# A change to a kernel

A Trainium2 kernel in raw Bass. Each change is traced through the code before it is run; then its result is given, and at the end why.

## The inputs

From the reference program:

~~~python
kernel_name = 'mk_decoder_preln_d2_seqx_r8_85d0f6'
~~~

The reference program's inputs, by name, type and shape:

~~~text
x: float32 [4, 256, 256]
ctx_512: float32 [4, 256, 64]
mask_SxS2_bk1: bool [256, 256]
mask_BxS2_bf0: bool [4, 256]
L0_attn_Wq: float32 [3, 256, 256]
L0_attn_Wk: float32 [3, 256, 256]
L0_attn_Wv: float32 [3, 256, 256]
L0_attn_fc_w: float32 [256, 256]
L0_attn_fc_b: float32 [256]
L0_xattn_W_k: float32 [64, 64]
L0_xattn_b_k: float32 [64]
L0_xattn_ln_gamma: float32 [256]
L0_xattn_ln_beta: float32 [256]
L0_ffn_W_up: float32 [16, 448, 256]
L0_ffn_W_gate: float32 [16, 448, 256]
L0_ffn_W_down: float32 [16, 256, 448]
L0_ffn_gate_inp: float32 [16, 256]
L1_attn_Wq: float32 [256, 256]
L1_attn_Wk: float32 [256, 256]
L1_attn_Wv: float32 [256, 256]
L1_attn_Wb: float32 [256, 16]
L1_attn_bb: float32 [16]
L1_attn_Wo: float32 [256, 256]
L1_xattn_Wq: float32 [64, 64]
L1_xattn_bq: float32 [64]
L1_xattn_Wk: float32 [64, 64]
L1_xattn_bk: float32 [64]
L1_ffn_gate_w: float32 [256, 64]
L1_ffn_gate_proj: float32 [64, 256, 96]
L1_ffn_up_proj: float32 [64, 256, 96]
L1_ffn_down_proj: float32 [64, 96, 256]
~~~

## The kernel

This version passes the check below. Parts that the changes do not touch are left out, as marked.

~~~python
from contextlib import ExitStack
import numpy as np
import concourse.bass as bass
from concourse import mybir
F32 = mybir.dt.float32
F32R = mybir.dt.float32r
BF16 = mybir.dt.bfloat16
F16 = mybir.dt.float16
I32 = mybir.dt.int32
U8 = mybir.dt.uint8
ALU = mybir.AluOpType
ACT = mybir.ActivationFunctionType
AX = mybir.AxisListType
P = 128
B, S, C = 4, 256, 256
TOKENS = B * S
TILES = TOKENS // P
TPB = S // P
KC = C // P
# ... lines 20 to 46 left out
    def link(instruction):
        count[0] += 1
        instruction.then_inc(semaphore, 1)
        engine.wait_ge(semaphore, count[0])
# ... lines 51 to 55 left out
        link(dve.scalar_tensor_tensor(out=t, in0=out, scalar=-0.5, in1=out, op0=ALU.mult, op1=ALU.mult))
        link(dve.tensor_tensor(t, t, v, ALU.mult))
        link(dve.scalar_tensor_tensor(out=out, in0=t, scalar=1.5, in1=out, op0=ALU.add, op1=ALU.mult))
def split_matmul(pe, out, stationary, moving, start, stop):
    for n, (a, b) in enumerate(PASSES):
        last = pe.matmul(out, stationary[a], moving[b], start=start and n == 0, stop=stop and n == 2,
                         skip_group_check=True)
    return last
def prologue(nc, k, io, norm):
    sem = lambda name: stage_semaphore(nc, k, name)
    with ExitStack() as own:
        tmp = lambda name, shape, dt: own.enter_context(nc.sbuf_tensor(name, shape, dt))
# ... lines 68 to 78 left out
        ones_set, product, high_out, low_out = sem("ones_set"), sem("pro_product"), sem("pro_high"), sem("pro_low")
        KVT, KV, QX, KX, M_, G_ = range(6)
# ... lines 81 to 83 left out
        with nc.Block() as block:
            @block.sync
            def _(sp):
                sp.dma_start(ctx_t[0:DC, :], io["ctx_t"]).then_inc(loaded_ctx, 16)
                for tile, w, bias in ((wkv, io["x0_wt"], io["x0_b"]), (wqx, io["x1_wqt"], io["x1_bq"]),
                                      (wkx, io["x1_wkt"], io["x1_bk"])):
                    sp.dma_start(tile[0:DC, :], w).then_inc(loaded_ctx, 16)
                    sp.dma_start(tile[DC:DC + 1, :], bias.rearrange("(a n) -> a n", a=1)).then_inc(loaded_ctx, 16)
# ... lines 92 to 97 left out
            def _(pool):
                pool.memset(k.ident[:], 0.0).then_inc(ident_set, 1)
# ... lines 100 to 103 left out
            def _(pe):
                pe.wait_ge(loaded_ctx, 16 * 7)
                pe.wait_ge(ones_set, 1)
                for n, (kind, i) in enumerate(jobs):
                    bank = k.ps[:, n % 8, :]
# ... lines 109 to 123 left out
                    else:
                        for e in range(KC):
                            for d in range(KC):
                                left = (wq if kind == M_ else wv)[:, i, d, e * P:(e + 1) * P]
# ... lines 128 to 135 left out
            def _(act):
                for n, (kind, i) in enumerate(jobs):
                    bank = k.ps[:, n % 8, :]
                    act.wait_ge(product, n + 1)
                    if kind in (KVT, QX, KX):
                        out = {KVT: k.kv_t, QX: q_x, KX: k_x}[kind]
                        act.activation(out[:, i * 512:(i + 1) * 512], bank[0:DC, :], ACT.Copy).then_inc(high_out, 1)
                    elif kind == KV:
                        act.activation(k.kv[:].rearrange("p t d -> p (t d)"), bank, ACT.Copy).then_inc(high_out, 1)
# ... lines 145 to 152 left out
            def _(dve):
                dve.memset(k.one[:], 1.0)
                dve.memset(ctx_t[DC:DC + 1, :], 1.0).then_inc(ones_set, 1)
# ... lines 156 to 174 left out
        sem = lambda what: stage_semaphore(nc, k, f"{name}_{what}")
        self.k = k
        self.stats, self.step, self.normed = sem("stats"), sem("step"), sem("normed")
# ... lines 178 to 181 left out
        link = make_link(dve, self.step)
# ... lines 183 to 219 left out
class Router:
    def __init__(self, nc, k, name, weights, experts):
        self.k, self.weights, self.experts = k, weights, experts
    def multiply(self, pe, norm):
        k, gate_w = self.k, self.weights.gate_w
        pe.wait_ge(self.weights.gate_in, 16)
        for t in range(TILES):
            pe.wait_ge(norm.high_out, t + 1)
            for c in range(KC):
                last = pe.matmul(k.ps[:, 6, t * self.experts:(t + 1) * self.experts],
                                 k.xt_whole[:, c, t * P:(t + 1) * P], gate_w[:, c, :], start=c == 0, stop=c == KC - 1,
                                 skip_group_check=True)
# ... lines 232 to 264 left out
def attention0(nc, k, io):
    sem = lambda what: stage_semaphore(nc, k, f"a0_{what}")
    with ExitStack() as own:
        tmp = lambda name, shape, dt: own.enter_context(nc.sbuf_tensor(name, shape, dt))
# ... lines 269 to 273 left out
        nmax = tmp("a0_nmax", [P, 2, TPB], F32)
        den = tmp("a0_den", [P, 2, TPB], F32)
        rden = tmp("a0_rden", [P, 2, TPB], F32)
# ... lines 277 to 280 left out
        valued, v_done, summed, added, step = sem("valued"), sem("v_done"), sem("summed"), sem("added"), sem("step")
        y_jobs = [(h, m, half) for h in range(AH) for m in range(KC) for half in range(2)]
        its = [(b, h) for b in range(B) for h in range(AH)]
        with nc.Block() as block:
            @block.sync
            def _(sp):
                sp.dma_start(fcb[:], io["a0_fcb"].rearrange("(a n) -> a n", a=1).broadcast_to([P, C])).then_inc(bias_in, 16)
# ... lines 288 to 294 left out
            def _(pe):
# ... lines 296 to 304 left out
                def attend(n):
# ... lines 306 to 308 left out
                    if h == 0 and b >= 2:
                        pe.wait_ge(added, b - 1)
# ... lines 311 to 345 left out
            def _(act):
# ... lines 347 to 350 left out
                for n, (b, h) in enumerate(its):
# ... lines 352 to 355 left out
                    for m in range(TPB):
                        last = act.activation(e32[:, n % 2, m, :], k.ps[:, 4 + n % 2, m * S:(m + 1) * S], ACT.Exp,
                                              bias=nmax[:, n % 2, m:m + 1], accum_out=den[:, n % 2, m:m + 1])
# ... lines 359 to 362 left out
                    act.activation(e[0][:, n % 2, :, :], e32[:, n % 2, :, :], ACT.Copy).then_inc(e_high, 1)
            @block.vector
            def _(dve):
# ... lines 366 to 371 left out
                def add(b):
# ... lines 373 to 376 left out
                    dve.tensor_tensor(xb, k.ps[:, b % 2, :].rearrange("p (t c) -> p t c", t=TPB), xb, ALU.add)\
                       .then_inc(added, 1)
# ... lines 379 to 406 left out
def cross0(nc, k, io, weights):
    sem = lambda what: stage_semaphore(nc, k, f"x0_{what}")
    with ExitStack() as own:
        tmp = lambda name, shape, dt: own.enter_context(nc.sbuf_tensor(name, shape, dt))
# ... lines 411 to 415 left out
        nmax = tmp("x0_nmax", [P, TILES], F32)
        den = tmp("x0_den", [P, TILES], F32)
        rden = tmp("x0_rden", [P, TILES], F32)
        loaded, mid_product, mid_out = sem("loaded"), sem("mid_product"), sem("mid_out")
        sim_product, stats, step, ready, exped, added = (sem("sim_product"), sem("stats"), sem("step"), sem("ready"),
                                                         sem("exped"), sem("added"))
        scaled, scores_product, scores_out = sem("scaled"), sem("scores_product"), sem("scores_out")
        scale = float(C) ** -0.5
        with nc.Block() as block:
            @block.sync
            def _(sp):
                for tile, row in ((gamma, io["x0_gamma"]), (beta, io["x0_beta"])):
                    sp.dma_start(tile[:], row.rearrange("(a n) -> a n", a=1).broadcast_to([P, S])).then_inc(loaded, 16)
# ... lines 429 to 456 left out
            def _(act):
# ... lines 458 to 461 left out
                for b in range(B):
                    act.wait_ge(scores_product, b + 1)
                    act.activation(scores_x[:, b * TPB:(b + 1) * TPB, :].rearrange("p t s -> p (t s)"), k.ps[:, b, :],
                                   ACT.Copy, scale=float(DC) ** -0.5).then_inc(scores_out, 1)
                for t in range(TILES):
                    act.wait_ge(ready, t + 1)
                    act.activation(sim[:, t, :], sim[:, t, :], ACT.Exp, bias=nmax[:, t:t + 1],
                                   accum_out=den[:, t:t + 1]).then_inc(exped, 1)
            @block.vector
            def _(dve):
# ... lines 472 to 484 left out
                for t in range(TILES):
                    dve.scalar_tensor_tensor(out=sim[:, t, :], in0=k.ps[:, 4 + t // TPB, (t % TPB) * S:(t % TPB + 1) * S],
                                             scalar=k.ln_mv[:, t, 0:1], in1=gamma[:], op0=ALU.subtract, op1=ALU.mult)\
                        .then_inc(scaled, 1)
                for t in range(TILES):
                    dve.wait_ge(scaled, t + 1)
                    link(dve.scalar_tensor_tensor(out=sim[:, t, :], in0=sim[:, t, :], scalar=k.ln_rstd[:, t:t + 1],
                                                  in1=beta[:], op0=ALU.mult, op1=ALU.add))
                    dve.tensor_reduce(nmax[:, t:t + 1], sim[:, t, :], AX.X, ALU.max, negate=True).then_inc(ready, 1)
                for t in range(TILES):
                    dve.wait_ge(exped, t + 1)
                    link(dve.reciprocal(rden[:, t:t + 1], den[:, t:t + 1]))
                    dve.scalar_tensor_tensor(out=k.x[:, t, :], in0=sim[:, t, :], scalar=rden[:, t:t + 1],
                                             in1=k.x[:, t, :], op0=ALU.mult, op1=ALU.add).then_inc(added, 1)
                dve.wait_ge(added, TILES)
def top_weights(dve, link, k, logits, r, chosen, width, top, wait_exp, signal_exp):
    for t in range(TILES):
        last = dve.max(r.top8[:, t, :], logits[:, t, 0:width])
# ... lines 503 to 510 left out
        last = dve.match_replace(chosen[:, t, :], r.top8[:, t, :], logits[:, t, :], -r.least)
# ... lines 512 to 525 left out
SLOTS = P
# ... lines 527 to 529 left out
ROW = C + E0
# ... lines 531 to 536 left out
class Experts0Tables:
    def __init__(self, nc, k, io, own):
        sem = lambda what: stage_semaphore(nc, k, f"e0_{what}")
        tmp = lambda name, shape, dt: own.enter_context(nc.sbuf_tensor(f"e0_{name}", shape, dt))
        self.k, self.gate = k, io["e0_router"]
        self.gate_w = tmp("gate_w", [P, KC, E0], F32)
        self.before = tmp("before", [P, P], BF16)
        self.ones = tmp("ones", [P, P], BF16)
# ... lines 545 to 556 left out
        self.rows = nc.dram_tensor("e0_rows", (TOKENS + SLOTS, ROW), F32, kind="Internal").ap()
# ... lines 558 to 575 left out
        down, at = self.sources[2][pair], 2 * KC * H0
        sp.dma_start(self.w[:, ring, at:at + H0T * C], down[:, H0T * C * j:H0T * C * (j + 1)]).then_inc(weights_in, 16)
        sp.dma_start(self.w[0:H0R, ring, at + H0T * C:], down[H0R * j:H0R * (j + 1), 2 * H0T * C:]).then_inc(weights_in, 16)
    def prepare(self, pool):
# ... lines 580 to 582 left out
        pool.memset(self.ones[:], 1.0).then_inc(const_set, 1)
# ... lines 584 to 604 left out
    def write_rows(self, sp, norm):
        k = self.k
        sp.wait_ge(self.const_set, 14)
        sp.dma_start(self.rows[TOKENS:TOKENS + SLOTS, :], self.zero[:]).then_inc(self.rows_out, 16)
# ... lines 609 to 611 left out
        sp.dma_start(self.rows[0:TOKENS, 0:C].rearrange("(t p) c -> p t c", p=P), k.xn[:]).then_inc(self.rows_out, 16)
        sp.wait_ge(self.rows_out, 16 * 2)
        sp.wait_ge(self.total_out, 16 * 2)
def experts0(nc, k, io, tables):
    sem = lambda what: stage_semaphore(nc, k, f"e0_{what}")
    with ExitStack() as own:
        tmp = lambda name, shape, dt: own.enter_context(nc.sbuf_tensor(f"e0_{name}", shape, dt))
        routed, w, weights_in = tables.routed, tables.w, tables.weights_in
        PADDED = E0 + 8 - TOP0
        logits = tmp("logits", [P, TILES, PADDED], F32)
        left = tmp("left", [P, TILES, PADDED], F32)
# ... lines 623 to 650 left out
        step, shifted, exped, w_ready = sem("step"), sem("shifted"), sem("exped"), sem("w_ready")
# ... lines 652 to 657 left out
        down_done, scaled = sem("down_done"), sem("scaled")
        scattered = k.ctx.enter_context(nc.semaphore("e0_scattered"))
        with nc.Block() as block:
# ... lines 661 to 683 left out
            def _(pool):
# ... lines 685 to 692 left out
                def scatter(b):
                    pool.wait_ge(scaled, b + 1)
# ... lines 695 to 707 left out
            def _(pe):
                pe.wait_ge(counted, 1)
                flat = chosen[:].rearrange("p t e -> p (t e)")
# ... lines 711 to 755 left out
                def down(b):
                    pe.wait_ge(ht_out, b + 1)
                    if b >= 1:
                        pe.wait_ge(scaled, b)
# ... lines 760 to 783 left out
            def _(act):
# ... lines 785 to 797 left out
                def scale(b):
# ... lines 799 to 802 left out
                    act.activation(y[:, b % 2, :], k.ps[:, 4, 0:C], ACT.Copy, scale=wcol[:, b:b + 1])\
                       .then_inc(scaled, 1)
# ... lines 805 to 814 left out
            def _(dve):
# ... lines 816 to 830 left out
                dve.tensor_tensor(chosen[:], left[:, :, 0:E0], logits[:, :, 0:E0], ALU.not_equal).then_inc(counted, 1)
# ... lines 832 to 886 left out
                def weigh(b):
# ... lines 888 to 890 left out
                    dve.scalar_tensor_tensor(out=picked_w[:, b % 2, :], in0=xg[:, b % XGRING, C:ROW], scalar=1.0,
                                             in1=own_col[:, b, :], op0=ALU.mult, op1=ALU.mult,
                                             accum_out=wcol[:, b:b + 1]).then_inc(weighed, 1)
# ... lines 894 to 908 left out
HN, HD = 16, 16
BLOCK = 32
SLOT = 64
# ... lines 912 to 916 left out
LQ, LK, RK = range(3)
KK, QK = range(2)
def attention1(nc, k, io):
    sem = lambda what: stage_semaphore(nc, k, f"a1_{what}")
    with ExitStack() as own:
        tmp = lambda name, shape, dt: own.enter_context(nc.sbuf_tensor(f"a1_{name}", shape, dt))
        NW = 2 * HN * HD
        VB = HN * HD + HN
        lt = [tmp(f"lt{j}", [P, 3, GROUPS, S], F32R) for j in range(2)]
        vq = tmp("vq", [P, P // BLOCK, TILES, HN // 4, HD], F32)
        et_qk = [tmp(f"et1{j}", [P, HN, E1COLS], F32) for j in range(2)]
        third = lambda j, n: et_qk[j][:].rearrange("p h c -> p (h c)")[:, n * TILES * HN * HD:(n + 1) * TILES * HN * HD]
# ... lines 929 to 934 left out
        dqk = nc.dram_tensor("a1_dqk", (2, HD, HN // 2, 2, 2, S), F32, kind="Internal").ap()
        def spread_slots(sp, b):
            for m in range(3):
                for a, part in enumerate((0, 1, 0) if m == RK else (0, 0, 1)):
                    for i in range(2):
                        first = SLOT * i + HD * a
                        rows = turned[b][part][:, min(m, 1), i, :] if b < B - 1 else dqk[part, :, :, min(m, 1), i, :]
                        sp.dma_start(lt[b % 2][first:first + HD, m, :, :].bitcast(F32), rows).then_inc(slots_in[b % 2], 16)
# ... lines 943 to 947 left out
        done_step, scored, maxed, exped = sem("step"), sem("scored"), sem("maxed"), sem("exped")
        d_step, d_done = sem("d_step"), sem("d_done")
        e_turned, et_out, s_ready, s_turn, s_in = (sem("e_turned"), sem("et_out"), sem("s_ready"), sem("s_turn"),
                                                   sem("s_in"))
        de_out, blk_in, inverted, dy_out = sem("de_out"), sem("blk_in"), sem("inverted"), sem("dy_out")
# ... lines 953 to 962 stand in the diff
        nothing = tmp("nothing", [P, 1], BF16)
        inv_pad = tmp("inv", [P, BLOCK + 1, BLOCK], F32)
        inv = inv_pad[:, 0:BLOCK, :]
        eye = tmp("eye", [P, BLOCK // 2, BLOCK // 2], F32)
        with ExitStack() as first:
# ... lines 968 to 971 left out
            tables = ft("tables", [P, TPB, 2, HD], F32)
            bb = ft("bb", [P, HN], F32)
            qk = ft("qk", [P, 2, 2, 2, HD, HN // 2], F32)
            ra = ft("ra", [P, 2, 2 * HN, HD], F32)
            rb = ft("rb", [P, 2, 2 * HN, HD], F32)
            def fetch(sp, norm):
# ... lines 978 to 983 left out
                sp.dma_start(bb[:], io["a1_bb"].rearrange("(a n) -> a n", a=1).broadcast_to([P, HN])).then_inc(w_in, 16)
                sp.dma_start(wo[:], io["a1_wo"].rearrange("(k p) n -> p k n", p=P)).then_inc(w_in, 16)
            def convert(act):
                act.wait_ge(w_in, 16 * 7)
                act.activation(w[0][:], w32[:], ACT.Copy).then_inc(w_split, 1)
            def prepare(pool, norm):
                pool.memset(identb[:], 0.0).then_inc(const_set, 1)
                pool.memset(mask[KK][:], 0.0).then_inc(const_set, 1)
                pool.memset(mask[QK][:], 0.0).then_inc(const_set, 1)
# ... lines 993 to 999 left out
                for kind, op in ((KK, ALU.is_gt), (QK, ALU.is_ge)):
# ... lines 1001 to 1012 left out
            with nc.Block() as block:
# ... lines 1014 to 1027 left out
                def _(pe):
                    def project_tile(t):
# ... lines 1030 to 1032 left out
                        for at, n, bank in ((0, NW, 0), (NW, VB, 1)):
                            for c in range(KC):
                                last = split_matmul(pe, k.ps[:, 2 * (t % 3) + bank, 0:n],
# ... lines 1036 to 1038 left out
                    def turn_tile(t):
# ... lines 1040 to 1042 left out
                        for x in range(2):
                            for i in range(2):
                                last = pe.transpose(k.ps[:, 6 + t % 2, (2 * x + i) * P:(2 * x + i + 1) * P],
                                                    qk[:, t % 2, x, i, :, :].rearrange("p d g -> p (d g)"), k.ident[:])
# ... lines 1047 to 1054 left out
                def _(act):
                    def high(t):
                        act.wait_ge(qk_turned, t + 1)
                        act.activation(turned[t // TPB][0][:, :, :, t % TPB * P:(t % TPB + 1) * P].rearrange("p x i s -> p (x i) s").bitcast(F32R),
                                       k.ps[:, 6 + t % 2, :].rearrange("p (a s) -> p a s", a=4), ACT.Copy).then_inc(high_out, 1)
                    for t in range(TILES):
                        act.wait_ge(projected, t + 1)
                        act.activation(v[:, t, :, :, :], k.ps[:, 2 * (t % 3) + 1, 0:HN * HD].rearrange("p (i g d) -> p g i d", g=4, d=HD),
                                       ACT.Copy)
                        act.activation(beta[:, t, :], k.ps[:, 2 * (t % 3) + 1, HN * HD:VB], ACT.Copy).then_inc(v_out, 1)
# ... lines 1065 to 1068 left out
                def _(dve):
# ... lines 1070 to 1074 left out
                    for t in range(TILES):
                        x = k.ps[:, 2 * (t % 3), :].rearrange("p (h d) -> p h d", d=HD)
                        table = lambda n, a, z: tables[:, t % TPB, n:n + 1, a:z].broadcast_to([P, 2 * HN, z - a])
# ... lines 1078 to 1080 left out
                        dve.tensor_tensor(ra[:, t % 2, :, :], x, table(0, 0, HD), ALU.mult)
# ... lines 1082 to 1084 left out
                        if t >= 1:
                            low(t - 1)
                    low(TILES - 1)
                    dve.wait_ge(v_out, TILES)
# ... lines 1089 to 1095 stand in the diff
        e = tmp("e", [P, 2, 2, E1COLS], F32)
        dg = tmp("dg", [P, 4, HN // 4, TPB, BLOCK], F32)
        blk_pad = tmp("blk", [P, BLOCK + 1, BLOCK], F32)
        blk = blk_pad[:, 0:BLOCK, :]
        prod = tmp("prod", [P, BLOCK * BLOCK], F32)
        d_prod = tmp("d_prod", [P, BLOCK * BLOCK // 8], F32)
        u = tmp("u", [P, TPB, HN // 2, 4 * HD], F32)
        u_of = lambda t, h: u[:, t, h // 2, 3 * HD * (h % 2):3 * HD * (h % 2) + HD]
        u_padded = lambda t, h: u[:, t, h // 2, 2 * HD * (h % 2):2 * HD * (h % 2) + 2 * HD]
# ... lines 1105 to 1107 left out
        rhs = tmp("rhs", [P, HN // 4, HD], F32)
        ot = tmp("ot", [P, KC, S], F32)
# ... lines 1110 to 1120 left out
        HB = BLOCK // 2
        W_AT = 3 * HB * HB
        STEPS = [("W", 0, 3), ("W", 3, 6), ("W", 6, 9), ("W", 9, 13), ("W", 13, 16)]
        STEPS += [("Y", 0, 6), ("Y", 6, 10), ("Y", 10, 13), ("Y", 13, 16)]
        FACTORS, TURN_S, S_IN = 9, 9, 10
        HALVES = {13: range(0, 4), 14: range(4, 8), 15: range(8, 12), 16: range(12, 15)}
# ... lines 1127 to 1133 stand in the diff
        def due(step, at):
            b, rest = divmod(step - at, PAIRS1)
            return b if rest == 0 and 0 <= b < B else -1
        def events(step, table):
            return [(due(step, at), table[at]) for at in table if due(step, at) >= 0]
# ... lines 1139 to 1141 left out
        def invert_diagonal(engine, link, terms, j):
            if j == 0:
                return engine.tensor_tensor(inv_d[:, :, :, 0:HB], eye[:].rearrange("p (o c) r -> p o c r", o=1).broadcast_to([P, 2, HB, HB]),
# ... lines 1145 to 1148 left out
            link(engine.tensor_tensor(terms, inv_d[:, :, 0:j, j:j + 1].broadcast_to([P, 2, j, n]),
                                      l_d[:, :, j + 1:HB, j:j + 1].rearrange("p g i o -> p g o i").broadcast_to([P, 2, j, n]), ALU.mult))
            return engine.tensor_tensor(below, below, terms, ALU.subtract)
        with nc.Block() as block:
# ... lines 1153 to 1158 stand in the diff
                    pool.wait_ge(exped, at + 1)
                    if n == 0 and b >= 1:
                        pool.wait_ge(de_out, 16 * 4 * b)
                    for q in range(P // BLOCK):
                        for t in range(TPB):
                            col = (2 * P if t else 0) + BLOCK * q
                            rows = slice(BLOCK * q, BLOCK * (q + 1))
                            pool.tensor_copy(dg[rows, head % 4:head % 4 + 2, head // 4, t, :], e[rows, at % 2, :, col:col + BLOCK])\
                                .then_inc(diag_out, 1)
                for b in range(B):
# ... lines 1169 to 1172 left out
                    pool.tensor_tensor(blk, blk, s_of_block(b).rearrange("p (r o) -> p r o", o=1).broadcast_to([P, BLOCK, BLOCK]),
                                       ALU.mult).then_inc(scaled, 1)
                    if b == B - 1:
                        continue
                    pool.wait_ge(scaled, b + 1)
# ... lines 1178 to 1187 left out
            def _(sp):
                def blocks_out(b):
                    sp.wait_ge(diag_out, 8 * (HN // 2) * (b + 1))
# ... lines 1191 to 1226 left out
            def _(pe):
                def scores(b, n):
                    at, kind, head = pair_of(b, n)
# ... lines 1230 to 1233 left out
                    left, right = lt[b % 2][:, LK if kind == KK else LQ, :, :], lt[b % 2][:, RK, :, :]
                    for i in range(2):
                        g, rows = (head + i) // 2, slice(SLOT * i, SLOT * i + 3 * HD)
                        bank = k.ps[:, 2 * (at % 2) + i, :]
                        pe.matmul(bank[:, 0:P], left[rows, g, 0:P], right[rows, g, 0:P], start=True, stop=False,
                                  skip_group_check=True)
                        pe.matmul(bank[:, P:E1COLS], left[rows, g, P:S], right[rows, g, 0:S], start=False, stop=False,
                                  skip_group_check=True)
                    for i in range(2):
                        bank = k.ps[:, 2 * (at % 2) + i, :]
                        pe.matmul(bank[:, 0:E1COLS], identb[:], nothing[:].broadcast_to([P, E1COLS]), start=False, stop=False,
                                  skip_group_check=True)
                        for col in (0, 2 * P):
                            last = pe.matmul(bank[:, col:col + P], identb[:], mask[kind][:], start=False, stop=True,
                                             skip_group_check=True)
                    last.then_inc(scored, 1)
                def turn_e(b, n):
                    at, kind, head = pair_of(b, n)
                    pe.wait_ge(exped, at + 1)
                    for i in range(2):
# ... lines 1254 to 1256 left out
                        for g in range(3):
                            last = pe.transpose(k.ps[:, 4 + i, g * P:(g + 1) * P],
                                                e[:, at % 2, i, g * P:(g + 1) * P], k.ident[:])
                        last.then_inc(e_turned, 1)
                def turn_s(b):
                    pe.wait_ge(s_ready, b + 1)
                    if b >= 2:
                        pe.wait_ge(added, b - 1)
# ... lines 1265 to 1267 left out
                    for q in range(P // BLOCK):
                        rows = slice(BLOCK * q, BLOCK * (q + 1))
                        pe.matmul(k.ps[rows, 7, 0:BLOCK], s.rearrange("p g i t -> p (g i t)"), k.ident[:, rows], start=True,
                                  stop=True, skip_group_check=True)
                    for q in range(P // BLOCK):
                        for g in range(4):
                            n = HN // 4 * TPB
                            last = pe.matmul(k.ps[BLOCK * g:BLOCK * (g + 1), 7, BLOCK + n * q:BLOCK + n * (q + 1)],
                                             k.ident[:, BLOCK * q:BLOCK * (q + 1)], s[:, g, :, :].rearrange("p i t -> p (i t)"),
                                             start=True, stop=True, skip_group_check=True)
                    last.then_inc(s_turn, 1)
                def solve_rest(b, s, part):
# ... lines 1280 to 1283 left out
                    a, sums = et[KK][b % 2], k.ps[:, bank_of(part), 0:HN // 4 * HD].rearrange("p (i d) -> p i d", d=HD)
                    if t == 1:
                        for h in heads_of(b, part):
                            last = pe.matmul(sums[quarter(h), h // 4, :], a[:, h, P + BLOCK * q:P + BLOCK * (q + 1)], u_of(0, h),
                                             start=h // 4 == heads_of(b, part)[0] // 4, stop=q == 0,
                                             skip_group_check=True)
                    if q > 0:
                        col = (2 * P if t else 0) + BLOCK * q
                        for h in heads_of(b, part):
                            last = pe.matmul(sums[quarter(h), h // 4, :], a[0:BLOCK * q, h, col:col + BLOCK],
                                             u_of(t, h)[0:BLOCK * q, :], start=t == 0, stop=True, skip_group_check=True)
                    last.then_inc(r_product, done_by(b))
                def solve_block(b, s, part):
                    q = s % 4
                    rows = slice(BLOCK * q, BLOCK * (q + 1))
                    if s == 0 and part == 0:
                        if b == 0:
                            pe.wait_ge(v_in, 16 * 16)
                        pe.wait_ge(xt_in[b % 2], 16 * 4 * (b // 2 + 1))
                        pe.wait_ge(et_out, 2 * PAIRS1 * b + (HN if b < B - 1 else 2 * HN))
# ... lines 1304 to 1310 stand in the diff
                        right = rhs[quarter(h), h // 4, :] if s else vq[quarter(h), 0, TPB * b, h // 4, :]
                        last = pe.matmul(k.ps[quarter(h), bank_of(part), 256 + h // 4 * HD:256 + (h // 4 + 1) * HD],
                                         xt[b % 2][quarter(h), h // 4, s, :], right, start=True, stop=True,
                                         skip_group_check=True)
# ... lines 1315 to 1320 stand in the diff
                            pe.wait_ge(s_in, b + 2)
                    a = et[QK][b % 2]
# ... lines 1323 to 1341 stand in the diff
                        for c in range(KC):
                            last = pe.matmul(k.ps[:, 7, t * C:(t + 1) * C], ot[:, c, t * P:(t + 1) * P], wo[:, c, :],
                                             start=c == 0, stop=c == KC - 1, skip_group_check=True)
                    last.then_inc(wo_product, 1)
                pe.wait_ge(const_set, 13)
                for step in range(LAST):
                    rows = events(step, SOLVE)
                    if due(step, PROJECT) >= 0:
                        project(due(step, PROJECT))
                    if step < PAIRS:
                        scores(step // PAIRS1, step % PAIRS1)
                    for b, row in rows:
                        for part in parts(b):
                            solve_rest(b, row, part)
                    if 1 <= step <= PAIRS:
                        turn_e((step - 1) // PAIRS1, (step - 1) % PAIRS1)
                    for b, row in rows:
                        for part in parts(b):
# ... lines 1360 to 1367 stand in the diff
            def _(act):
                def exps(b, n):
                    at, kind, head = pair_of(b, n)
                    act.wait_ge(maxed, 2 * (at + 1))
                    if at >= 2:
                        act.wait_ge(e_turned, 2 * (at - 1))
                        if (at - 2) % PAIRS1 < HN // 2:
                            last_b, last_n = (at - 2) // PAIRS1, (at - 2) % PAIRS1
                            act.wait_ge(diag_out, 8 * (HN // 2 * last_b + last_n + 1))
# ... lines 1377 to 1385 stand in the diff
                    if b >= 2 and n == 0:
                        act.wait_ge(r_product, 14 * (b - 1))
                    if b >= 2 and n == HN // 2:
                        act.wait_ge(o_product, b - 1)
# ... lines 1390 to 1394 left out
                        act.wait_ge(slots_in[0], 16 * 18 * 2)
                    for i in range(2):
                        act.wait_ge(e_turned, 2 * at + i + 1)
# ... lines 1398 to 1407 stand in the diff
                        out_e((step - 1) // PAIRS1, (step - 1) % PAIRS1)
            @block.vector
            def _(dve):
                link = make_link(dve, done_step)
                dve.wait_ge(u_zeroed, 1)
                def maxima(b, n):
                    at, kind, head = pair_of(b, n)
                    dve.wait_ge(scored, at + 1)
                    pair = k.ps[:, 2 * (at % 2):2 * (at % 2) + 2, :]
                    for t, cols in ((0, slice(0, P)), (1, slice(P, E1COLS))):
                        dve.tensor_reduce(nmax[:, kind, head:head + 2, t], pair[:, :, cols], AX.X, ALU.max, negate=True)\
# ... lines 1419 to 1425 stand in the diff
                    link(dve.tensor_tensor(s, s, not_first[:].rearrange("p (a t) -> p a t", a=1).broadcast_to([P, HN, TPB]),
                                           ALU.mult))
                    if b >= 2:
# ... lines 1429 to 1431 left out
                def bring_s(b):
                    dve.wait_ge(s_turn, b + 1)
                    if b >= 2:
                        dve.wait_ge(scaled, b - 1)
# ... lines 1436 to 1438 left out
                def invert(b, steps):
                    for kind, a, z in steps:
# ... lines 1441 to 1443 left out
                        if kind == "W":
                            terms = prod[:, 0:n * HB * (HB - a)].rearrange("p (c j k) -> p c j k", c=n, j=HB)
                            left = inv[:, a:z, a:HB].rearrange("p c (o k) -> p c o k", o=1).broadcast_to([P, n, HB, HB - a])
                            right = blk[:, HB:BLOCK, a:HB].rearrange("p (o j) k -> p o j k", o=1)\
                                .broadcast_to([P, n, HB, HB - a])
                            to, negate = wt[:, a:z, :], False
                        else:
                            terms = prod[:, 0:HB * n * z].rearrange("p (c i j) -> p c i j", c=HB, i=n)
                            left = wt[:, :, 0:z].rearrange("p c (o j) -> p c o j", o=1).broadcast_to([P, HB, n, z])
                            right = inv[:, HB:HB + z, HB + a:HB + z].rearrange("p (o j) i -> p o i j", o=1)\
                                .broadcast_to([P, HB, n, z])
                            to, negate = inv[:, 0:HB, HB + a:HB + z], True
                        link(dve.tensor_tensor(terms, left, right, ALU.mult))
# ... lines 1457 to 1461 left out
                def invert_halves(b, columns):
                    for j in columns:
                        if j == 0:
                            dve.wait_ge(scaled, b + 1)
                            dve.wait_ge(dy_out, 16 * b)
                        link(invert_diagonal(dve, link, prod, j))
                def right_side(b, s, part):
# ... lines 1469 to 1476 left out
                    f = share(b)[:, s % 4, some, s // 4:s // 4 + 1].broadcast_to([P, len(heads_of(b, part)) // 4, HD])
                    link(dve.tensor_tensor(rhs[:, some, :],
                                           k.ps[:, bank_of(part), 0:HN // 4 * HD].rearrange("p (i d) -> p i d", d=HD)[:, some, :],
# ... lines 1480 to 1482 left out
                def out_u(b, s, part):
                    t, q = s // 4, s % 4
                    rows = slice(BLOCK * q, BLOCK * (q + 1))
                    dve.wait_ge(u_product, solved(b, s + 1, part))
                    first, n = heads_of(b, part)[0] // 4, len(heads_of(b, part)) // 4
                    for g in range(4):
                        to = u[rows, t, :, :].rearrange("p (i a) c -> p i a c", a=2)\
                            [:, first:first + n, g // 2, 3 * HD * (g % 2):3 * HD * (g % 2) + HD]
                        last = dve.tensor_copy(to, k.ps[BLOCK * g:BLOCK * (g + 1), bank_of(part),
# ... lines 1492 to 1510 stand in the diff
                    xb = k.x[:, TPB * b:TPB * (b + 1), :]
                    dve.tensor_tensor(xb, k.ps[:, 7, :].rearrange("p (t c) -> p t c", t=TPB), xb, ALU.add).then_inc(added, 1)
                for step in range(LAST):
# ... lines 1514 to 1520 left out
                            right_side(b, row, part)
                    for b, columns in events(step, HALVES):
                        if b == B - 1:
# ... lines 1524 to 1531 stand in the diff
                        add(due(step, ADD))
                    if due(step, FACTORS) >= 0:
                        factors(due(step, FACTORS))
                    if due(step, S_IN) >= 0:
                        bring_s(due(step, S_IN))
def cross1(nc, k, io, weights):
    sem = lambda what: stage_semaphore(nc, k, f"x1_{what}")
    with ExitStack() as own:
        tmp = lambda name, shape, dt: own.enter_context(nc.sbuf_tensor(f"x1_{name}", shape, dt))
# ... lines 1541 to 1546 left out
        nmax = tmp("nmax", [P, TILES], F32)
        den = tmp("den", [P, TILES], F32)
        loaded, step, ready, exped, mask_set = sem("loaded"), sem("step"), sem("ready"), sem("exped"), sem("mask_set")
        mask_in, mask_cast = sem("mask_in"), sem("mask_cast")
        far = lambda t: k.ps[:, t // TPB, (t % TPB) * S:(t % TPB + 1) * S]
        def fetch(sp, norm):
            sp.dma_start(query_mask[:], io["x1_mask"].rearrange("(t p) s -> p t s", p=P)).then_inc(mask_in, 16)
            sp.dma_start(key_mask[:], io["x1_pad"].rearrange("(a b) s -> a b s", a=1).broadcast_to([P, B, S]))\
# ... lines 1555 to 1557 left out
        def convert(act):
            act.activation(identb[:], k.ident[:], ACT.Copy).then_inc(mask_cast, 1)
            act.wait_ge(mask_in, 32)
            act.activation(query_far[:], query_mask[:], ACT.Copy, scale=MASKED).then_inc(mask_cast, 1)
            act.activation(key_far[:], key_mask[:], ACT.Copy, scale=MASKED).then_inc(mask_cast, 1)
        layernorm(nc, k, "ln4", fetch, weights.prepare, convert, split=False, turned=False)
        with nc.Block() as block:
            @block.tensor
            def _(pe):
                pe.wait_ge(mask_cast, 3)
                for b in range(B):
                    for t in range(TPB * b, TPB * (b + 1)):
                        pe.matmul(far(t), identb[:], query_far[:, t % TPB, :], start=True, stop=False, skip_group_check=True)
                        last = pe.matmul(far(t), identb[:], key_far[:, b, :], start=False, stop=True, skip_group_check=True)
                    last.then_inc(mask_set, 1)
            @block.scalar
            def _(act):
                for t in range(TILES):
                    act.wait_ge(ready, t // TPB + 1)
                    act.activation(scores[:, t, :], scores[:, t, :], ACT.Exp, bias=nmax[:, t:t + 1]).then_inc(exped, 1)
                weights.spread_out(act)
            @block.vector
            def _(dve):
                link = make_link(dve, step)
                dve.wait_ge(loaded, 16)
                for b in range(B):
# ... lines 1584 to 1588 left out
                    dve.tensor_reduce(nmax[:, tiles], scores[:, tiles, :], AX.X, ALU.max, negate=True).then_inc(ready, 1)
# ... lines 1590 to 1601 left out
class Experts1Weights:
    def __init__(self, nc, k, io, own):
        sem = lambda what: stage_semaphore(nc, k, f"e1_{what}")
        tmp = lambda name, shape, dt: own.enter_context(nc.sbuf_tensor(f"e1_{name}", shape, dt))
# ... lines 1606 to 1628 left out
    def prepare(self, pool, norm):
        pool.tensor_tensor(self.pattern[:], self.k.ident[:, 0:E1], self.k.ident[:, E1:P], ALU.add).then_inc(self.pattern_set, 1)
# ... lines 1631 to 1636 left out
    def convert(self, act):
        act.sem_inc(self.cast_done, RING)
        for j in range(RING):
            act.wait_ge(self.weights_in[j], 16)
            act.activation(self.w[:, j, :], self.staged[:, j, :], ACT.Copy).then_inc(self.cast_done, 1)
    def finish(self, act, norm):
        act.wait_ge(norm.high_out, TILES)
        act.activation(self.xb[:], self.x_whole[:], ACT.Copy).then_inc(self.x_cast, 1)
def experts1(nc, k, io, out, weights):
    sem = lambda what: stage_semaphore(nc, k, f"e1_{what}")
    with ExitStack() as own:
        tmp = lambda name, shape, dt: own.enter_context(nc.sbuf_tensor(f"e1_{name}", shape, dt))
# ... lines 1649 to 1661 left out
        step, shifted, exped = sem("step"), sem("shifted"), sem("exped")
# ... lines 1663 to 1668 left out
        with nc.Block() as block:
# ... lines 1670 to 1730 left out
            def _(act):
# ... lines 1732 to 1735 left out
                for n in range(2):
                    act.activation(w_turned[:, n * 512:(n + 1) * 512], k.ps[:, 1 + n, :], ACT.Copy).then_inc(w_out, 1)
# ... lines 1738 to 1745 left out
                for t in range(TILES):
                    act.activation(ob[:, t, :], k.ps[:, 4 + t // 2, (t % 2) * C:(t % 2 + 1) * C], ACT.Copy).then_inc(ob_out, 1)
# ... lines 1748 to 1782 left out
        k.ps = ctx.enter_context(nc.psum_tensor("ps", [P, 8, 512], F32))
        k.x = sb("x", [P, TILES, C], F32)
        k.ident = sb("ident", [P, P], F32)
        k.one = sb("one", [P, 1], F32)
# ... lines 1787 to 1822 left out
def expert_pairs(w, down=False):
    pairs = w.reshape(PAIRS, 2, H0, C)
    rows = np.concatenate([pairs[:, 0, 0:384], pairs[:, 1, 0:384], pairs[:, 0, 384:], pairs[:, 1, 384:]], axis=1)
# ... lines 1826 to 1861 left out
def kernel(**inputs):
# ... lines 1863 to 1866 left out
    io = {
        name: nc.dram_tensor(f"in_{name}", a.shape, mybir.dt.from_np(a.dtype), kind="ExternalInput").ap()
# ... lines 1869 to 1873 left out
~~~

## The check

Each version is built for the chip and then run in the instruction-level simulator with its race detector on. The run must end, and the outputs must be finite and agree with the reference within bounds. A version can fail by a data race, a semaphore race, a deadlock, NaN or inf, wrong values, a read of memory that it has not written, or a refusal by the build. The simulator fills memory that was never written with NaN and refuses most reads of bytes that still belong to an earlier tile. The race detector takes semaphore waits and drains, with what follows from them, as order. Queue order serves between TensorE's matmuls and transposes, except in the row-tile case below; on another engine it does not order a compute instruction's write after an earlier compute instruction's read, whatever the distance. It also counts as data races, when nothing orders them, two engines on one PSUM bank and 32-partition quadrant, reads included; two matmuls from different row tiles of one tiling mode into one bank and quadrant; and two Pool instructions in which different Q7 cores both read or both write the same 16 partitions, the cores being counted from each operand's start partition. A wait on an engine's compute instruction covers its earlier compute instructions. Most reads of SBUF or PSUM bytes last written under another tensor's name are refused, padding included.

## Change 1, to the kernel above

~~~diff
--- before.py
+++ after.py
@@ -953,10 +953,9 @@
         xt_in = [sem("xt_in0"), sem("xt_in1")]
         v_in = sem("v_in")
         r_product, r_ready, u_product, u_out = sem("r_product"), sem("r_ready"), sem("u_product"), sem("u_out")
-        o_product, o_ready, den_ready, den_turned, den_out, wo_product, added = (
-            sem("o_product"), sem("o_ready"), sem("den_ready"), sem("den_turned"), sem("den_out"), sem("wo_product"),
-            sem("added"))
-        diag_out, scaled, u_zeroed = sem("diag_out"), sem("scaled"), sem("u_zeroed")
+        o_product, o_ready, den_ready, wo_product, added = (
+            sem("o_product"), sem("o_ready"), sem("den_ready"), sem("wo_product"), sem("added"))
+        diag_out, scaled, u_zeroed, ones_set = sem("diag_out"), sem("scaled"), sem("u_zeroed"), sem("ones_set")
         identb = tmp("identb", [P, P], BF16)
         mask = [tmp(f"mask{kind}", [P, P], BF16) for kind in range(2)]
         not_first = tmp("not_first", [P, TPB], F32)
@@ -1089,7 +1088,8 @@
                     dve.tensor_tensor(beta[:], beta[:], bb[:].rearrange("p (a h) -> p a h", a=1).broadcast_to([P, TILES, HN]),
                                       ALU.add)
         nmax = tmp("nmax", [P, 2, HN, TPB], F32)
-        den = tmp("den", [P, 2, 2, HN, TPB], F32)
+        den = tmp("den", [P, 2, HN, TPB], F32)
+        one_of_two = tmp("one_of_two", [P, 4 * HD], F32)
         rden = tmp("rden", [P, HN, TPB], F32)
         srow = tmp("srow", [P, B, HN, TPB], F32)
         s_rows = tmp("s_rows", [P, 2, BLOCK + P // BLOCK * HN // 4 * TPB], F32)
@@ -1127,7 +1127,7 @@
         REST = {17: STEPS[0:1], 18: STEPS[1:2], 19: STEPS[2:3] + STEPS[4:5], 20: STEPS[3:4], 21: STEPS[5:6], 22: STEPS[6:7],
                 23: STEPS[7:8], 24: STEPS[8:9]}
         SOLVE = {27 + s: s for s in range(BLOCKS1)}
-        INVERT_DEN, TURN_DEN, OUT_DEN, WEIGH_O, PROJECT, ADD = 35, 36, 37, 40, 41, 41
+        WEIGH_O, PROJECT, ADD = 40, 41, 41
         ATTEND = {35: range(0, 3), 36: range(3, 6), 37: range(6, 9), 38: range(9, 12), 39: range(12, 16)}
         PAIRS = PAIRS1 * B
         LAST = PAIRS1 * (B - 1) + ADD + 1
@@ -1153,6 +1153,11 @@
             @block.gpsimd
             def _(pool):
                 pool.memset(u[:], 0.0).then_inc(u_zeroed, 1)
+                pool.memset(one_of_two[:], 0.0).then_inc(ones_set, 1)
+                pool.wait_ge(ones_set, 1)
+                pool.memset(one_of_two[:, 0:HD], 1.0).then_inc(ones_set, 1)
+                pool.memset(one_of_two[:, 3 * HD:4 * HD], 1.0).then_inc(ones_set, 1)
+                pool.wait_ge(ones_set, 3)
                 link = make_link(pool, d_step)
                 def diagonal(b, n):
                     at, kind, head = pair_of(b, n)
@@ -1304,7 +1309,7 @@
                         if b >= 1:
                             pe.wait_ge(u_out, 16 * b)
                             pe.wait_ge(o_product, b)
-                            pe.wait_ge(den_out, b)
+                            pe.wait_ge(den_ready, b)
                     if s > 0:
                         pe.wait_ge(r_ready, rest_solved(b, s, part))
                     for h in heads_of(b, part):
@@ -1315,6 +1320,7 @@
                     last.then_inc(u_product, done_by(b))
                 def attend(b, heads):
                     if heads[0] == 0:
+                        pe.wait_ge(ones_set, 3)
                         pe.wait_ge(u_out, 16 * (b + 1))
                         pe.wait_ge(et_out, 2 * PAIRS1 * (b + 1))
                         if b + 1 < B:
@@ -1323,19 +1329,14 @@
                     for h in heads:
                         rows = slice(2 * HD * (h % 8 // 2), 2 * HD * (h % 8 // 2 + 1))
                         at = S * (h // 8)
-                        pe.matmul(k.ps[rows, 7, at:at + S], u_padded(0, h), a[:, h, 0:S], start=h < 8 and h % 2 == 0,
-                                  stop=False, skip_group_check=True)
-                        last = pe.matmul(k.ps[rows, 7, at + P:at + S], u_padded(1, h), a[:, h, S:S + P], start=False,
-                                         stop=True, skip_group_check=True)
+                        ones = one_of_two[:, 2 * HD * (h % 2):2 * HD * (h % 2 + 1)]
+                        for bank, left in ((6, (ones, ones)), (7, (u_padded(0, h), u_padded(1, h)))):
+                            pe.matmul(k.ps[rows, bank, at:at + S], left[0], a[:, h, 0:S], start=h < 8 and h % 2 == 0,
+                                      stop=False, skip_group_check=True)
+                            last = pe.matmul(k.ps[rows, bank, at + P:at + S], left[1], a[:, h, S:S + P], start=False,
+                                             stop=True, skip_group_check=True)
                     if heads[-1] == HN - 1:
                         last.then_inc(o_product, 1)
-                def turn_den(b):
-                    pe.wait_ge(den_ready, b + 1)
-                    for c in range(KC):
-                        for t in range(TPB):
-                            last = pe.transpose(k.ps[:, 6, (c * TPB + t) * P:(c * TPB + t + 1) * P],
-                                                ot[:, c, t * P:(t + 1) * P], k.ident[:])
-                    last.then_inc(den_turned, 1)
                 def project(b):
                     pe.wait_ge(o_ready, b + 1)
                     for t in range(TPB):
@@ -1360,8 +1361,6 @@
                             solve_block(b, row, part)
                     for b, heads in events(step, ATTEND):
                         attend(b, heads)
-                    if due(step, TURN_DEN) >= 0:
-                        turn_den(due(step, TURN_DEN))
                     if due(step, TURN_S) >= 0:
                         turn_s(due(step, TURN_S))
             @block.scalar
@@ -1377,9 +1376,9 @@
                     for i in range(2):
                         bank = k.ps[:, 2 * (at % 2) + i, :]
                         for t, cols in ((0, slice(0, P)), (1, slice(P, E1COLS))):
+                            sums = {"accum_out": den[:, b % 2, head + i, t:t + 1]} if kind == KK else {}
                             last = act.activation(e[:, at % 2, i, cols], bank[:, cols], ACT.Exp,
-                                                  bias=nmax[:, kind, head + i, t:t + 1],
-                                                  accum_out=den[:, kind, b % 2, head + i, t:t + 1])
+                                                  bias=nmax[:, kind, head + i, t:t + 1], **sums)
                     last.then_inc(exped, 1)
                 def out_e(b, n):
                     at, kind, head = pair_of(b, n)
@@ -1398,10 +1397,6 @@
                         act.activation(et[kind][b % 2][:, head + i, :], k.ps[:, 4 + i, 0:E1COLS], ACT.Copy)\
                            .then_inc(et_out, 1)
                 for step in range(LAST):
-                    done = due(step, OUT_DEN)
-                    if done >= 0:
-                        act.wait_ge(den_turned, done + 1)
-                        act.activation(ot[:].rearrange("p c s -> p (c s)"), k.ps[:, 6, :], ACT.Copy).then_inc(den_out, 1)
                     if step < PAIRS:
                         exps(step // PAIRS1, step % PAIRS1)
                     if 1 <= step <= PAIRS:
@@ -1419,7 +1414,7 @@
                            .then_inc(maxed, 1)
                 def factors(b):
                     dve.wait_ge(exped, PAIRS1 * b + HN // 2)
-                    link(dve.reciprocal(rden[:], den[:, KK, b % 2, :, :]))
+                    link(dve.reciprocal(rden[:], den[:, b % 2, :, :]))
                     s = srow[:, b, :, :]
                     link(dve.tensor_tensor(s, rden[:], beta[:, TPB * b:TPB * (b + 1), :].rearrange("p t h -> p h t"),
                                            ALU.mult))
@@ -1492,19 +1487,13 @@
                                                         256 + first * HD:256 + (first + n) * HD]
                                                .rearrange("p (i d) -> p i d", d=HD))
                     last.then_inc(u_out, done_by(b))
-                def invert_den(b):
-                    link(dve.reciprocal(rden[:], den[:, QK, b % 2, :, :]))
+                def weigh_o(b):
+                    dve.wait_ge(o_product, b + 1)
                     if b >= 1:
                         dve.wait_ge(wo_product, b)
-                    for t in range(TPB):
-                        last = dve.tensor_copy(
-                            ot[:, :, t * P:(t + 1) * P].rearrange("p c (h d) -> p c h d", h=8),
-                            rden[:, :, t:t + 1].rearrange("p (c h) o -> p c h o", c=KC).broadcast_to([P, KC, 8, HD]))
-                    last.then_inc(den_ready, 1)
-                def weigh_o(b):
-                    dve.wait_ge(den_out, b + 1)
-                    dve.wait_ge(o_product, b + 1)
                     flat = ot[:].rearrange("p c s -> p (c s)")
+                    dve.reciprocal(flat, k.ps[:, 6, :]).then_inc(den_ready, 1)
+                    dve.wait_ge(den_ready, b + 1)
                     dve.tensor_tensor(flat, k.ps[:, 7, :], flat, ALU.mult).then_inc(o_ready, 1)
                 def add(b):
                     dve.wait_ge(wo_product, b + 1)
@@ -1524,8 +1513,6 @@
                             invert_halves(b, columns)
                     for b, steps in events(step, REST):
                         invert(b, steps)
-                    if due(step, INVERT_DEN) >= 0:
-                        invert_den(due(step, INVERT_DEN))
                     if due(step, WEIGH_O) >= 0:
                         weigh_o(due(step, WEIGH_O))
                     if due(step, ADD) >= 0:
~~~

### Trace

1. The hunks, in order.
   - Semaphores: `den_turned` and `den_out` go; `ones_set` comes.
   - `den` shrinks from [P,2,2,HN,TPB] to [P,2,HN,TPB]; `one_of_two` [P,64] F32 is new.
   - The steps `INVERT_DEN, TURN_DEN, OUT_DEN` = 35, 36, 37 go.
   - Pool gains three memsets and two waits.
   - `solve_block` waits on `den_ready` instead of `den_out`.
   - `attend` waits on `ones_set` and writes banks 6 and 7.
   - `turn_den` and its call go.
   - `exps` gives `accum_out` only for KK.
   - The ACT copy of bank 6 into `ot` goes.
   - `factors` reindexes `den`.
   - `invert_den` goes; `weigh_o` takes the reciprocal of bank 6 into `ot`, then multiplies by bank 7.

2. Space. `den` was 2·2·16·2·4 = 512 bytes per partition and is now 256. `one_of_two` is 64·4 = 256. The sum is unchanged, and there is one semaphore fewer.

3. Are the bytes of `one_of_two` all written before PE reads them? `pool.memset(one_of_two[:], 0.0)` covers 0:64 and increments to 1; `wait_ge(ones_set, 1)` orders the overlapping writes after it. The next two memsets write 0:16 and 48:64, disjoint, both from partition 0, so each Q7 core stays on its own 16 partitions. PE waits for 3, reachable only when all three are done. The wait at 1 can be met only by the first memset, since the others are issued after it. Neither wait is ambiguous. Pool waits on nothing but itself here, so no cycle starts.

4. The values in bank 6. For even h, `ones` is columns 0:32, ones in 0:16 and zeros in 16:32. For odd h it is 32:64, zeros in 32:48 and ones in 48:64. `u_padded` uses the same shape, with the odd head's u at 3·HD. So rows 32·(h%8//2)+16·(h%2)+d of bank 6 receive the column sums for the head whose product is in the same rows of bank 7.
   The E layout: `scores` puts queries 0..127 × keys 0..127 in columns 0:128, queries 128..255 × keys 0..127 in 128:256, and queries 128..255 × keys 128..255 in 256:384. Transposed per block, `a[:, h, 0:S]` has first-half keys for all 256 queries, and `a[:, h, S:S+P]` has second-half keys for the last 128. Summing over partitions gives exactly the old accumulated denominator, adding the two blocks for t=1. `nmax` is per query, so it cancels between banks 6 and 7.

5. The written bits. By the Trainium skill's PSUM page, a `first_mm` clears the 2 KiB bank over the quadrants it writes.
   - h=0: start, rows 0:32, columns 0:256 overwritten; then 128:256 accumulates.
   - h=1: no start, accumulates on 0:256; zeros fall on the even head's rows.
   - h=2, 4, 6 do this for quadrants 1, 2, 3.
   - h=8: at=256, start False, bits there were cleared by h=0, so it overwrites; h=9 adds.
   - h=15: quadrant 3, columns 256:512, last.

   Could another PE write to bank 6 fall between steps 35 and 39? Scores use banks 0..3, `turn_e` 4 and 5, `turn_s` 7. `bank_of` is left out, but solving runs at 27..34 for b and 43..50 for b+1 (PAIRS1 = 16), so no solve step falls inside. After h=15 all 128×512 words hold a sum. The row maximum contributes about 1 to each, so the reciprocal meets no zero.

6. Bank 6 against its earlier users. Before `attend(b)`, DVE reads solve results, possibly in bank 6. `pe.wait_ge(u_out, 16 * (b + 1))` needs the last `out_u(b)`; it covers DVE's earlier reads, and those followed the completed solve matmuls. That also separates the 32-row solve tiles from the 128-row attend tiles. For B-1 with two parts, the total of 64 likewise covers both parts.

7. Bank 6 against its next users. `solve_block(b, 0, 0)` for b≥1 waits `den_ready` ≥ b, which the reciprocal of b-1 raises on completion. `solve_rest` at s=0 comes earlier in the step; t=0 and q=0 take neither printed matmul branch. So the first solve write to bank 6 follows the wait. The next start there clears bits only after the reciprocal has read.

8. `weigh_o`, b=0: wait `o_product` ≥ 1. The increment rides on h=15's second bank-7 matmul; matmuls complete in program order, so the bank-6 ones are finished. The reciprocal writes `ot`, `den_ready` becomes 1, DVE waits 1, then multiplies. The read after write is closed by that wait. b=1: `wo_product` ≥ 1 means `project(0)` has read `ot` before the overwrite; it also follows `o_ready`, hence the earlier multiply. b=3: the same with 3 and 4. Operands: one PSUM input each, F32, [P,512] against KC·S = 512; legal on VectorE.

9. Bank 7 at the end: `project(b)` waits `o_ready` b+1, so DVE has finished reading both banks. `turn_s(b+2)` at relative step 41 waits `added` b+1, which is `add(b)`. For `attend(3)` the `u_out` wait covers `add(2)`, issued earlier on DVE.

10. Removed waits. `den_out` also told PE and DVE that ACT had reached step 37. Did anything else lean on that?
    - `nmax[kind, head]` is rewritten 16 steps later, after `scored`; the scores waits in lines 1230 to 1233 are left out, but bank reuse every second pair needs a guard on every step, so it cannot have depended on the once-per-batch `den_out`.
    - `et[QK]` is rewritten by `out_e(b, 8)` after `o_product` ≥ b-1. That increment follows the new bank-6 reads of `a` too.
    - `u` is rewritten only after `solve_block` has waited `o_product` b.
    - ACT no longer touches `ot` or bank 6.

11. `den` reuse: `exps(b+2)` overwrites `den[b % 2]` after `maxed`, raised by DVE reductions issued after `factors(b)` and its linked reciprocal. In `factors(b)`, `exped` ≥ 16b+8 covers all eight KK pairs, so every element of `den[b % 2]` is written. `rden` now has one user, with links.

12. Deadlock? `weigh_o(b)` at step 40 needs attend's end at PE step 39 and `project(b-1)` at relative step 25. PE at 41 needs `o_ready` from DVE step 40. Solve at 43 needs `den_ready` from step 40. Every wait points backwards in steps.

13. Dtypes: `one_of_two`, `u` and `et_qk` are F32, so both new matmul operands match. The new sums use the exact E copies, so precision does not drop.

14. Weighed: no fault follows from the printed lines. The riskiest new access is the attend write and DVE reciprocal on bank 6, shared with solving; `pe.wait_ge(u_out, 16 * (b + 1))` and `pe.wait_ge(den_ready, b)` close its two sides. The forecast is a pass, with residual doubt in the unseen `bank_of` and hidden waits.

Verdict before the run: it passes the check (chance of passing: 91 in 100).

### Result

The version passed the check. It also gave the right result on a Trainium2 chip.

## Why change 1 passed

A near version failed with a data race:

~~~text
RaceCondition: Serialization hazard (Pool instruction with Q7 core 2 writing SBUF partitions 32-47 then Pool instruction with Q7 core 0 writing SBUF partitions 32-47): the earlier instruction is Pool instruction #151 and engine Pool is only synchronized with Pool instructions through #149 when the current instruction issues; two Q7 cores both reading, or both writing, the same 16 SBUF partitions at the same time can corrupt data and hang the Pool engine (seen on trn2 hardware). Make the Pool engine wait for the earlier instruction's completion before it issues the current one.
Earlier instruction:
[cut]
~~~

From that version to this one:

~~~diff
--- before.py
+++ after.py
@@ -1158,4 +1158,5 @@
                 pool.memset(one_of_two[:, 0:HD], 1.0).then_inc(ones_set, 1)
                 pool.memset(one_of_two[:, 3 * HD:4 * HD], 1.0).then_inc(ones_set, 1)
+                pool.wait_ge(ones_set, 3)
                 link = make_link(pool, d_step)
                 def diagonal(b, n):
~~~

The easiest place to break is Pool's own queue. The `one_of_two` memsets start at partition 0, so Q7 core 2 writes partitions 32-47. The next printed Pool data instructions are the copies of `diagonal`. Their operands start at `BLOCK * q`, so at q = 1 core 0 writes partitions 32-47.

Only `pool.wait_ge(ones_set, 3)` closes this. Of the three `one_of_two` memsets, `pool.wait_ge(ones_set, 1)` covers just the zero fill. In `diagonal`, `pool.wait_ge(exped, at + 1)` does not help: the first `exped` needs no later `ones_set` increment, because PE's wait for 3 comes only in `attend`.

The near version lacks exactly that wait. Its message has Pool #151 unfinished and Pool synchronized only through #149, with core 2 and then core 0 writing partitions 32-47. Likely #149 is the zero fill, #151 the memset of `3 * HD:4 * HD`, and the later instruction a `diagonal` copy at q = 1; the message as cut names none of them.

The older `u` memset has the same shape. It was, and is, protected by `dve.wait_ge(u_zeroed, 1)`, which precedes `maxed` and so `exped`.

The deciding rule comes from the message: two cores must not write the same 16 partitions without a completion wait between the instructions. The Trainium skill's GPSIMD page adds that consecutive Pool instructions are no barrier between cores.

The trace in hindsight. The forecast was right. One sentence is false as written: step 12's "Every wait points backwards in steps." Some waits are met within the same step: `add(b)` on DVE at relative step 41 waits for `wo_product` from `project(b)` on PE at step 41, and `turn_s(b+2)`, later in that PE step, waits for that `add(b)`. No cycle follows, because `project(b)` comes before `turn_s` in PE's step and its own wait is for `o_ready` from step 40. Steps 5 to 8 decided it, ordering bank 6 through `u_out`, `o_product` and `den_ready`. Step 3 checked the Q7 cores only among the memsets ("each Q7 core stays on its own 16 partitions") and never set them against the `diagonal` copies that start at partition 32, so the job of Pool's wait for 3 went unseen. Step 5 left `bank_of` unseen, and step 10 argued about the waits in lines left out and inferred that they guard the bank reuse without `den_out`. The pass settles these for the checker, and the chip run gave the right result.

To carry over. When Pool memsets over all partitions are added ahead of Pool instructions whose operands start at another partition, recount the Q7 cores for both, and find a Pool wait, direct or through other engines, that covers the last memset.
